# A change to a kernel

A Trainium2 kernel in raw Bass. Each change is traced through the code before it is run; then its result is given, and at the end why.

## The inputs

The reference program's inputs, by name, type and shape:

~~~text
L0_attn_x: float32 [4, 512, 256]
L0_attn_wq: float32 [256, 256]
L0_attn_bq: float32 [256]
L0_attn_wk: float32 [256, 256]
L0_attn_bk: float32 [256]
L0_attn_wv: float32 [256, 256]
L0_attn_bv: float32 [256]
L0_attn_wg: float32 [256, 256]
L0_attn_bg: float32 [256]
L0_attn_wo: float32 [256, 256]
L0_attn_bo: float32 [256]
L0_attn_gn_w: float32 [256]
L0_attn_gn_b: float32 [256]
L0_attn_gamma: float32 [16]
L0_ffn_gate_kernel: float32 [256, 8]
L0_ffn_w0_kernel: float32 [8, 256, 512]
L0_ffn_w1_kernel: float32 [8, 256, 512]
L0_ffn_wo_kernel: float32 [8, 512, 256]
L0_c: float32 [4, 256]
L0_wmod: float32 [256, 1536]
~~~

## The kernel

This version passes the check below. Parts that the changes do not touch are left out, as marked.

~~~python
from contextlib import ExitStack
import concourse.bass as bass
from concourse import mybir
F32 = mybir.dt.float32
F32R = mybir.dt.float32r
I32 = mybir.dt.int32
U32 = mybir.dt.uint32
ALU = mybir.AluOpType
ACT = mybir.ActivationFunctionType
AX = mybir.AxisListType
P = 128
B, S, D = 4, 512, 256
H, DH = 16, 16
FT = D // P
# ... lines 15 to 31 left out
PAIRS = 4
SETS = 2
def front_items():
    per_batch = [("hT0", "act"), ("hT1", "act"), ("q0", "act"), ("q1", "act"), ("k0", "act"), ("k1", "act"),
                 ("v01", "dve"), ("kd01", "dve"), ("kd23", "dve"), ("v23", "dve"), ("g0", "act"), ("g1", "act")]
    per_batch += [(f"s{u}{j}", "dve") for u in range(SETS) for j in range(PAIRS)]
# ... lines 38 to 40 left out
def tail_items():
    items = []
    for b in range(B + 1):
        if b >= 2:
            items.append((b - 2, "rank", "dve"))
        if b >= 1:
            items += [(b - 1, n, "dve") for n in ("gn", "wo01", "wo23")]
        if b == B - 1:
            items.append((b, "counts", "dve"))
# ... lines 50 to 57 left out
class Ring:
# ... lines 59 to 69 left out
    def drains(self, b, name):
        return self.drain_of(self.place[b, name])
# ... lines 72 to 74 left out
def adaln_block(nc, x, wq, bq, wk, bk, wv, bv, wg, bg, wo, bo, gn_w, gn_b, gamma,
                gate_k, w0, w1, wo_e, c, wmod, out):
    ctx = ExitStack()
    with ctx:
# ... lines 79 to 106 left out
        dmask = sb("dmask", [P, PAIRS, FT, 2, CH])
# ... lines 108 to 124 left out
        sm = sb("sm", [P, SETS, PAIRS, 2, FT, 2, CH])
# ... lines 126 to 180 left out
        front = Ring(front_items(), ps[2:6], sem("front_full"), {"act": sem("front_act"), "dve": sem("front_dve")})
        tail = Ring(tail_items(), ps[6:8], sem("tail_full"), {"act": sem("tail_act"), "dve": sem("tail_dve")})
# ... lines 183 to 199 left out
        gn_stat, gn_full, gn_dev, gn_ab, ro_ready, prod_ready = sems(
            "gn_stat gn_full gn_dev gn_ab ro_ready prod_ready")
# ... lines 202 to 205 left out
        pad_ready, pad_early, pad_out, tls_ready, table_pe, tab_ready = sems(
            "pad_ready pad_early pad_out tls_ready table_pe tab_ready")
# ... lines 208 to 219 left out
        def run_steps(eng, step, first=0):
# ... lines 221 to 223 left out
            eng.wait_ge(tab_ready, 4)
# ... lines 225 to 253 left out
        def wait(eng, pair):
            if pair is not None:
                eng.wait_ge(pair[0], pair[1])
# ... lines 257 to 264 left out
        def _(sp):
# ... lines 266 to 292 left out
            def store_x(b, done_sem):
                wait(sp, tail.drains(b, "wo23"))
# ... lines 295 to 321 left out
            sp.wait_ge(tab_ready, 2)
# ... lines 323 to 339 left out
            sp.wait_ge(tab_ready, 4)
# ... lines 341 to 354 left out
        def _(pool):
# ... lines 356 to 393 left out
            def group_power(b):
                wait(pool, tail.drains(b, "gn"))
# ... lines 396 to 400 left out
                g.tensor_tensor(qd[:, ft, :].rearrange("p (c n) -> p c n", c=NCH),
                                qT[:, ft, :].rearrange("p (c n) -> p c n", c=NCH),
                                qdec[:, ft, 0:CH].unsqueeze(1).broadcast_to([P, NCH, CH]),
                                ALU.mult).then_inc(qd_ready, 1)
            def modulate(b):
                hv = h2[:, :, 0:D]
                pool.wait_ge(sbcb_in, 16 * (b + 1))
                pool.wait_ge(tail.full, tail.filled(b, "h2T1"))
                g.tensor_tensor(hv, hv, sbcb[:, D:2 * D].unsqueeze(1).broadcast_to([P, NC, D]),
                                ALU.mult).then_inc(h2m_ready, 1)
                pool.wait_ge(h2m_ready, b + 1)
                g.tensor_tensor(hv, hv, sbcb[:, 0:D].unsqueeze(1).broadcast_to([P, NC, D]),
                                ALU.add).then_inc(h2_ready, 1)
            def scale_wo(b):
                if b:
                    pool.wait_ge(tail.full, tail.filled(b - 1, "wo23"))
                pool.wait_ge(ga_in[b % 2], 16 * (b // 2 + 1))
                g.tensor_tensor(wob[:, :, :], wo_s[:, :, :], ga_bc[:, b % 2:b % 2 + 1, :].broadcast_to([P, FT, D]),
                                ALU.mult).then_inc(wob_ready, 1)
            def add_bias(b):
                bog = ga_bc[:, b % 2:b % 2 + 1, :]
                pool.wait_ge(wob_ready, b + 1)
                g.tensor_tensor(bog, bog, bo_bc[:, :].unsqueeze(1), ALU.mult).then_inc(bog_ready, 1)
                xb = xs[:, NC * b:NC * b + NC, :]
                pool.wait_ge(xn_ready, NC * b + NC)
                pool.wait_ge(bog_ready, b + 1)
                g.tensor_tensor(xb, xb, bog.broadcast_to([P, NC, D]), ALU.add).then_inc(x1_ready, 1)
            def scatter(b, tiles):
                if 0 in tiles:
                    settle(pool, [(idx_ready, b + 1), (row_ready, b + 1), (gb_rows, 16 * NC * (b + 1)),
                                  (h2_ready, b + 1)], pool_passed)
                for t in tiles:
                    for k in range(TOPK):
                        g.indirect_dma_start(routed, bass.IndirectOffsetOnAxis(ap=idx[:, k, t:t + 1], axis=0),
                                             h2[:, t, :], None).then_inc(scattered, 16)
            pool.sem_inc(added_ok, 4)
            pool.wait_ge(const_ready, CONSTS)
            first_scale(0)
            for b in range(B):
                p = b - 1
                if p >= 0:
                    group_power(p)
                decay_q(b, 0)
                decay_q(b, 1)
                if p >= 1:
                    scatter(p - 1, range(NC))
                if p >= 0:
                    second_scale(p)
                if b == 0:
                    for later in range(1, B):
                        first_scale(later)
                    pool.wait_ge(wo_in, 16 * 2)
                scale_wo(b)
                add_bias(b)
                if p >= 0:
                    modulate(p)
            group_power(B - 1)
            scatter(B - 2, range(NC))
            second_scale(B - 1)
            def weights_lo(i, s):
                e = pool.value_load(table(i)[0:1, 1, bass.ds(i, 1)], min_val=0, max_val=E - 1)
                pool.wait_ge(w_hi_ready[1], i + (1 - EARLY))
                g.tensor_tensor(w_lo[1], expert_up(e, 1), w_hi[1].bitcast(F32), ALU.subtract)\
                    .then_inc(w_lo_ready[1], 1)
            def add_rows(i, s, first=False):
                if not first:
                    pool.wait_ge(added, 16 * i)
                    pool.sem_inc(added_ok, 1)
                settle(pool, [(y_done, i + 3)], pool_passed)
                g.indirect_dma_start(out, bass.IndirectOffsetOnAxis(
                    ap=meta[s % 4][:, TOK - D:TOK - D + 1].bitcast(I32), axis=0), ey[s % 2], None,
                    compute_op=ALU.add).then_inc(added, 16)
                if not (isinstance(i, int) and not EARLY <= i + 3 < N_TILES):
                    weights_lo(i + 3, s + 3)
            pool.wait_ge(x2_out, 16 * (B - 1))
            pool.wait_ge(prod_ready, FT * B)
            g.memset(tmpl, 0.0).then_inc(tmpl_zero, 1)
            pool.wait_ge(tmpl_zero, 1)
            g.iota(tmpl[:, TOK:TOK + 1].bitcast(I32), [[0, 1]], base=NTOK, channel_multiplier=1).then_inc(tmpl_ready, 1)
            for i in range(EARLY):
# ... lines 481 to 488 stand in the diff
            loops = (N_TILES - 3 - EARLY) // 4
            with pool.Fori(0, loops) as j:
                for s in range(EARLY, EARLY + 4):
                    add_rows(4 * j + s, s)
            for i in range(EARLY + 4 * loops, N_TILES):
                add_rows(i, i)
        @block.scalar
        def _(act):
            a = nc.scalar
            act.wait_ge(c_in, 16)
            a.activation(c_t, c_s, ACT.Tanh, scale=0.5).then_inc(tanh_c, 1)
            act.dma_start(bq_s[:, :], col(bq)).then_inc(bq_in, 16)
            for s, v in ((bk_s, bk), (bg_s, bg), (gnw_s, gn_w), (gnb_s, gn_b)):
                act.dma_start(s[:, :], col(v)).then_inc(small_in, 16)
            act.dma_start(bv_bc[:, :], bv.partition_broadcast(P)).then_inc(small_in, 16)
            act.dma_start(bo_bc[:, :], bo.partition_broadcast(P)).then_inc(small_in, 16)
            act.dma_start(gam_bc[:, :], gamma.partition_broadcast(P)).then_inc(small_in, 16)
            for ft in range(FT):
                act.dma_start(gcol[:, ft:ft + 1], gamma[ft * HPT:(ft + 1) * HPT].unsqueeze(1).unsqueeze(2)
                              .broadcast_to([HPT, DH, 1])).then_inc(small_in, 16)
            def normed(b):
                act.wait_ge(shift1, b + 1)
                if b:
                    act.wait_ge(tail.full, tail.filled(b - 1, "stO"))
                for t in range(NC):
                    i = NC * b + t
                    a.activation(xn[:, t, :], tile_of_x(i), ACT.Identity, scale=rs1[:, i:i + 1],
                                 bias=nmr1[:, i:i + 1]).then_inc(xn_ready, 1)
            def features(b):
                for ft in range(FT):
                    act.wait_ge(front.full, front.filled(b, f"hT{ft}"))
                    a.activation(hT[:, ft, :], front.bank(b, f"hT{ft}")[:, :], ACT.Identity,
                                 scale=ca1T[:, ft, b:b + 1], bias=saT[:, ft, b:b + 1])\
                        .then_inc(front.drained["act"], 1)
            def queries(b):
                for ft in range(FT):
                    act.wait_ge(front.full, front.filled(b, f"q{ft}"))
                    src = front.bank(b, f"q{ft}")[:, :]
                    a.activation(qT[:, ft, :], src, ACT.Identity, bias=bq_s[:, ft:ft + 1]).then_inc(qt_ready, 1)
                    for q in range(2):
                        last = a.activation(qeo[:, ft, :, q, :], src.rearrange("p (c n) -> p c n", c=NCH),
                                            ACT.Identity, scale=par[:, q:q + 1], bias=bqp[:, q, ft:ft + 1])
                    last.then_inc(front.drained["act"], 1)
            def keys(b, ft):
                act.wait_ge(front.full, front.filled(b, f"k{ft}"))
                a.activation(kT[:, ft, :], front.bank(b, f"k{ft}")[:, :], ACT.Identity,
                             bias=bk_s[:, ft:ft + 1]).then_inc(front.drained["act"], 1)
            def gate(b, ft):
                act.wait_ge(front.full, front.filled(b, f"g{ft}"))
                a.activation(z[:, ft, :], front.bank(b, f"g{ft}")[:, :], ACT.Identity,
                             bias=bg_s[:, ft:ft + 1]).then_inc(z_ready, 1)
                a.activation(th[:, ft, :], front.bank(b, f"g{ft}")[:, :], ACT.Tanh, scale=0.5,
                             bias=bgh_s[:, ft:ft + 1]).then_inc(z_ready, 1)
                act.wait_ge(z_ready, 2 * (FT * b + ft + 1))
                act.sem_inc(front.drained["act"], 1)
            def group_normed(b):
                act.wait_ge(gn_ab, b + 1)
                for ft in range(FT):
                    for r in range(2):
                        a.activation(ro[:, ft, :].rearrange("p (t r n) -> p t r n", r=2, n=CH)[:, :, r, :],
                                     ret_of(r, ft), ACT.Identity, scale=gA[:, ft:ft + 1],
                                     bias=gB[:, ft:ft + 1]).then_inc(ro_ready, 1)
            def h2_features(b, tiles=range(FT)):
                for ft in tiles:
                    act.wait_ge(tail.full, tail.filled(b, f"h2T{ft}"))
                    a.activation(h2T[b][:, ft, :], tail_bank(b, f"h2T{ft}")[:, :], ACT.Identity,
                                 scale=cb1T[:, ft, b:b + 1], bias=sbT[:, ft, b:b + 1]).then_inc(tail.drained["act"], 1)
            def second_normed(b):
                act.wait_ge(shift2, b + 1)
                if b:
                    act.wait_ge(scattered, SCATTERS * b)
                for t in range(NC):
                    a.activation(h2[:, t, 0:D], tile_of_x(NC * b + t), ACT.Identity, scale=rs2[:, t:t + 1],
                                 bias=nmr2[:, t:t + 1]).then_inc(h2n_ready, 1)
            def top_tanh(b):
                act.wait_ge(vd_ready, b + 1)
                a.activation(vt[:, :], vd[:, :], ACT.Tanh, scale=0.5).then_inc(vt_ready, 1)
            normed(0)
            act.wait_ge(modT_ready, 2)
            features(0)
# ... lines 569 to 605 left out
            def weights_hi(i, s, which):
                if isinstance(i, int) and i == EARLY:
                    act.wait_ge(tab_ready, 4)
# ... lines 609 to 613 left out
            def act_step(i, s, between=None):
                if not (isinstance(i, int) and not 0 <= i - 1 < N_TILES):
                    turn_back(i - 1, s - 1)
                if between is not None:
                    between()
# ... lines 619 to 629 left out
            act_step(3, 3, between=lambda: h2_features(b, [1]))
# ... lines 631 to 633 left out
        def _(dve):
# ... lines 635 to 641 left out
                def wait(self):
                    dve.wait_ge(self.s, self.k)
# ... lines 644 to 747 left out
            def states(b):
# ... lines 749 to 761 left out
                wait(dve, tail.drains(b, "stO"))
# ... lines 763 to 769 left out
            def masks(b, u):
                if u:
                    dve.wait_ge(z_done, FT * b + (1 if b == B - 1 else FT))
                for j in range(PAIRS):
# ... lines 774 to 798 left out
            def group_scale(b):
                dve.wait_ge(grstd, b + 1)
                tl.link(v.scalar_tensor_tensor(out=gA[:, :], in0=grs[:, :], scalar=0.5, in1=gnw_s[:, :],
                                               op0=ALU.mult, op1=ALU.mult))
                tl.link(v.tensor_tensor(gt[:, :], gav[:, :, 0], gA[:, :], ALU.mult))
                v.tensor_tensor(gB[:, :], gnb_s[:, :], gt[:, :], ALU.subtract).then_inc(gn_ab, 1)
            def gated(b):
                dve.wait_ge(z_done, FT * b + FT)
                for ft in range(FT):
                    dve.wait_ge(ro_ready, 2 * FT * b + 2 * ft + 2)
# ... lines 809 to 811 left out
            def attention_out(b):
                dve.wait_ge(x1_ready, b + 1)
                for n, t0 in (("wo01", 0), ("wo23", 2)):
# ... lines 815 to 818 left out
                    wait(dve, tail.drains(b, n))
# ... lines 820 to 826 left out
            def choose_top(b):
                wait(dve, tail.drains(b, "logits"))
# ... lines 829 to 863 left out
            def rows_of_tokens(b):
                wait(dve, tail.drains(b, "rank"))
# ... lines 866 to 887 left out
            def tiles_before(rnd):
                table_full(rnd, 1, "counts")
                ins = v.tensor_scalar(cnti[:, :], table_ps(rnd, "counts")[0:E, 0:1], float(P - 1) * rnd, None, ALU.add)
                if rnd:
                    tb.link(ins)
                else:
                    ins.then_inc(tail.drained["dve"], 1)
                    wait(dve, tail.drains(B - 1, "counts"))
# ... lines 896 to 898 left out
            def tile_columns(rnd):
# ... lines 900 to 904 left out
                else:
                    ins.then_inc(tail.drained["dve"], 1)
                    wait(dve, tail.drains(B - 1, "firsts"))
# ... lines 908 to 922 left out
            def table_rows(rnd):
# ... lines 924 to 928 left out
                v.tensor_scalar(tabi[rnd][:, 0, lo:hi], src[0:1, 128 + lo:128 + hi], float(PAD_ROW), None,
                                ALU.add).then_inc(tab_ready, 1)
                ins = v.tensor_copy(tabi[rnd][:, 1, lo:hi], src[0:1, 128 + N_TILES + lo:128 + N_TILES + hi])
                if rnd:
                    ins.then_inc(tab_ready, 1)
                else:
                    ins.then_inc(tail.drained["dve"], 1)
                    wait(dve, tail.drains(B - 1, "fold"))
                    dve.sem_inc(tab_ready, 1)
                dve.wait_ge(tab_ready, 2 * rnd + 2)
            for b in range(B):
                p, last = b - 1, b == B - 1
                if p >= 0:
# ... lines 942 to 946 left out
                    if p >= 1:
                        rows_of_tokens(p - 1)
                    if last:
                        tiles_of_experts(0)
                    group_scale(p)
                    gated(p)
                rows_v(b, "v01", 0)
                if p >= 0:
                    attention_out(p)
                if last:
                    tiles_before(0)
                rows_k(b)
                rows_v(b, "v23", 2)
                fr.wait()
                if b == 0:
                    first_stats(1)
                states(b)
                if last:
                    tile_columns(0)
                if b == 0:
                    first_stats(2)
                gates(b, 0)
                masks(b, 0)
                if last:
                    table_rows(0)
                else:
                    gates(b, 1)
                if b == 0:
                    first_stats(3)
                masks(b, 1)
                if p >= 0:
                    take_logits(p)
                    choose_top(p)
                    choose_places(p)
                    choose_weights(p)
            def take_rows(i, s):
                dve.wait_ge(rt_full, i + 1)
                turned = ps[4][:, 0:D].rearrange("p (k n) -> p k n", k=FT)
                if early(i):
                    v.tensor_copy(rT[s % 2], turned).then_inc(rt_dve, 1)
                else:
                    v.tensor_copy(rT_hi[s % 2], turned).then_inc(rt_hi, 1)
                    dve.wait_ge(rt_hi, i + (1 - EARLY))
                    v.tensor_tensor(rT_lo[s % 2], turned, rT_hi[s % 2].bitcast(F32), ALU.subtract).then_inc(rt_dve, 1)
                dve.wait_ge(added_ok, i + 1)
                v.tensor_copy(meta[s % 4][:, :].bitcast(I32), rows[s % 2][:, D:ROW].bitcast(I32)).then_inc(row_used, 1)
            def silu_mul(i, s):
                dve.wait_ge(th_done, i + 1)
                v.scalar_tensor_tensor(out=eth[s % 2], in0=eth[s % 2], scalar=1.0, in1=up_ps[s % 2][0][:, :],
                                       op0=ALU.add, op1=ALU.mult).then_inc(in_done, 1)
            def hidden(i, s):
                dve.wait_ge(up1_full, i + 1)
                dve.wait_ge(in_done, 2 * i + 5)
                dve.wait_ge(it_full, i + 1)
                v.tensor_tensor(ein[s % 2], eth[s % 2], up_ps[s % 2][1][:, :], ALU.mult).then_inc(in_done, 1)
            def weighted(i, s):
                e = dve.value_load(table(i)[0:1, 1, bass.ds(i, 1)], min_val=0, max_val=E - 1)
                dve.wait_ge(dn_full, i + 3)
                dve.wait_ge(added_ok, i + 3)
                v.scalar_tensor_tensor(out=ey[s % 2], in0=down_ps,
                                       scalar=meta[s % 4][:, bass.ds(e, 1)], in1=meta[s % 4][:, GB - D:META],
                                       op0=ALU.mult, op1=ALU.mult).then_inc(y_done, 1)
            def weights_lo(i, s):
                e = dve.value_load(table(i)[0:1, 1, bass.ds(i, 1)], min_val=0, max_val=E - 1)
                dve.wait_ge(w_hi_ready[0], i + (1 - EARLY))
                v.tensor_tensor(w_lo[0], expert_up(e, 0), w_hi[0].bitcast(F32), ALU.subtract)\
                    .then_inc(w_lo_ready[0], 1)
            def dve_step(i, s, hidden_made=False):
                const = isinstance(i, int)
                if not hidden_made and not (const and not 0 <= i - 1 < N_TILES):
                    hidden(i - 1, s - 1)
                if not (const and not 0 <= i - 2 < N_TILES):
                    weighted(i - 2, s - 2)
                if not (const and not 0 <= i + 1 < N_TILES):
                    take_rows(i + 1, s + 1)
                if not (const and not 0 <= i < N_TILES):
                    silu_mul(i, s)
                if not (const and not EARLY <= i + 1 < N_TILES):
                    weights_lo(i + 1, s + 1)
            b = B - 1
# ... lines 1027 to 1046 stand in the diff
                dve_step(i, i, hidden_made=i == 2)
                if i == 3:
                    take_logits(b)
                    choose_top(b)
                    choose_places(b)
                    choose_weights(b)
                elif i == 4:
                    places(b)
                    rows_of_tokens(b)
                    tiles_of_experts(1)
                elif i == 5:
                    tiles_before(1)
                elif i == 6:
                    tile_columns(1)
                elif i == 7:
                    table_rows(1)
            run_steps(dve, dve_step, first=8)
        @block.tensor
        def _(pe):
            mm, tr = nc.tensor.matmul, nc.tensor.transpose
            pe.wait_ge(silu_ready, 1)
            pe.wait_ge(const_ready, CONSTS)
            for k in range(FT):
                last = tr(ps[4][:, k * B:(k + 1) * B], c_t[:, k * P:(k + 1) * P], ident[0:B, 0:B])
            last.then_inc(setup_pe, 1)
            pe.wait_ge(silu_ready, 2)
            pe.wait_ge(wmod_in, 16)
            def mod_columns(u, at):
                for m in range(FT):
                    for k in range(FT):
                        last = mm(ps[5][:, (u * FT + m) * B:(u * FT + m + 1) * B],
                                  wmod_s[:, k, at * D + m * P:at * D + (m + 1) * P], siluT[:, k, 0:B],
                                  start=k == 0, stop=k == FT - 1)
                return last
            mod_columns(0, 0)
            mod_columns(1, 1).then_inc(setup_pe, 1)
            pe.wait_ge(modT_ready, 2)
            def turn_x(b):
                for ft in range(FT):
                    n = f"hT{ft}"
                    if ft == 0:
                        pe.wait_ge(xn_ready, NC * b + NC)
                    wait(pe, front.free(b, n))
                    for t in range(NC):
                        last = tr(front.bank(b, n)[:, t * P:(t + 1) * P], xn[:, t, ft * P:(ft + 1) * P], ident[:, :])
                    last.then_inc(front.full, 1)
            def project(b, w, s, ft):
                n = f"{w}{ft}"
                wait(pe, front.free(b, n))
                for k in range(FT):
                    last = mm(front.bank(b, n)[:, :], s[:, k, ft * P:(ft + 1) * P], hT[:, k, :],
                              start=k == 0, stop=k == FT - 1)
                last.then_inc(front.full, 1)
            def rows_k(b):
                wait(pe, front.drains(b, "k1"))
                for n, c0 in (("kd01", 0), ("kd23", 2)):
                    wait(pe, front.free(b, n))
                    for c in range(2):
                        for ft in range(FT):
                            last = tr(front.bank(b, n)[:, c * D + ft * P:c * D + (ft + 1) * P],
                                      kT[:, ft, (c0 + c) * P:(c0 + c + 1) * P], ident[:, :])
                    last.then_inc(front.full, 1)
            def rows_v(b, n, t0):
                wait(pe, front.free(b, n))
                for t in range(2):
                    for k in range(FT):
                        last = mm(front.bank(b, n)[:, t * D:(t + 1) * D], hT[:, k, (t0 + t) * P:(t0 + t + 1) * P],
                                  wv_s[:, k, :], start=k == 0, stop=k == FT - 1)
                last.then_inc(front.full, 1)
            def state_parts(b):
                wait(pe, front.drains(b, "kd23"))
                wait(pe, front.drains(b, "v23"))
                for n in ("stE", "stO"):
                    wait(pe, tail_free(b, n))
                for t in range(NC):
                    for ft in range(FT):
                        for r in range(2 if t < NC - 1 else 1):
                            for j in range(PAIRS):
                                at = (ft * NC + t) * 2 * DH
                                last = mm(tail.bank(b, "stO" if r else "stE")[32 * j:32 * j + 32, at:at + 2 * DH],
# ... lines 1127 to 1146 left out
            def from_states(b):
                pe.wait_ge(qd_ready, FT * b + FT)
                pe.wait_ge(state_ready, b + 1)
                pe.wait_ge(ro_ready, 2 * FT * b)
                for c in range(1, NCH):
                    r, t = c % 2, c // 2
                    for ft in range(FT):
                        for j in range(PAIRS):
# ... lines 1155 to 1158 left out
            def values(b, u):
                wait(pe, front.drains(b, f"s{u}{PAIRS - 1}"))
                for t in range(2):
                    for i in range(FT):
                        for q in range(2):
                            for r in range(2):
# ... lines 1165 to 1167 left out
                                for j in range(PAIRS):
# ... lines 1169 to 1174 left out
            def average(b):
                pe.wait_ge(gn_stat, b + 1)
                wait(pe, tail_free(b, "gn"))
                mm(tail.bank(b, "gn")[:, 0:2 * FT], blkavg[:, :], gmv[:, :, :].rearrange("p k m -> p (k m)"),
                   start=True, stop=True).then_inc(gn_full, 1)
            def average_dev(b):
                pe.wait_ge(gn_dev, b + 1)
                mm(tail.bank(b, "gn")[:, 8:8 + FT], blkavg[:, :], gd2[:, :], start=True, stop=True)\
                    .then_inc(tail.full, 1)
            def out_rows(b):
                pe.wait_ge(wob_ready, b + 1)
                pe.wait_ge(prod_ready, FT * b + FT)
                for n, t0 in (("wo01", 0), ("wo23", 2)):
                    wait(pe, tail_free(b, n))
                    for t in range(2):
                        for k in range(FT):
                            last = mm(tail.bank(b, n)[:, t * D:(t + 1) * D], ro[:, k, (t0 + t) * P:(t0 + t + 1) * P],
                                      wob[:, k, :], start=k == 0, stop=k == FT - 1)
                    last.then_inc(tail.full, 1)
# ... lines 1194 to 1201 left out
            def router(b):
                wait(pe, tail_free(b, "logits"))
                wait(pe, tail.drains(b, "h2T1"))
# ... lines 1205 to 1215 left out
            def counts(rnd):
                if rnd:
                    pe.wait_ge(pad_ready, 1)
                    dst, full = table_ps(1, "counts"), table_pe
                else:
                    pe.wait_ge(pad_early, 1)
                    wait(pe, tail_free(B - 1, "counts"))
                    dst, full = table_ps(0, "counts"), tail.full
                rows_so_far = carry[:, 0, :] if rnd else carry_early[:, :]
                mm(dst[0:E, 0:1], rows_so_far, ident[:, 0:1], start=True, stop=True).then_inc(full, 1)
            def firsts(rnd):
                pe.wait_ge(tls_ready, 2 * rnd + 1)
                if rnd:
                    dst, full = table_ps(1, "firsts"), table_pe
                else:
                    wait(pe, tail_free(B - 1, "firsts"))
                    dst, full = table_ps(0, "firsts"), tail.full
                mm(dst[0:E, 1:2], tri[0:E, 0:E], tls[:, :], start=True, stop=True).then_inc(full, 1)
            def fold(rnd):
                pe.wait_ge(tls_ready, 2 * rnd + 2)
                if rnd:
                    dst, full = table_ps(1, "fold"), table_pe
                else:
                    wait(pe, tail_free(B - 1, "fold"))
                    dst, full = table_ps(0, "fold"), tail.full
                mm(dst[0:1, 128:128 + 2 * N_TILES], ones[0:E, 0:1], tab[:, :, :].rearrange("e a n -> e (a n)"),
                   start=True, stop=True).then_inc(full, 1)
            def turn_rows(i, s):
                pe.wait_ge(row_in[s % 2], 16 * row_loads(i, s))
                if not (isinstance(i, int) and i < 1):
                    pe.wait_ge(rt_dve, i)
                for k in range(FT):
                    last = tr(ps[4][:, k * P:(k + 1) * P], rows[s % 2][:, k * P:(k + 1) * P], ident[:, :])
                last.then_inc(rt_full, 1)
            turn_x(0)
            for k in range(FT):
                for m in range(4):
                    last = mm(ps[6][32 * m:32 * m + 32, 0:D], siluT[:, k, :],
                              wmod_s[:, k, 2 * D + m * D:2 * D + (m + 1) * D],
                              start=k == 0, stop=k == FT - 1, skip_group_check=True)
            mod_columns(2, 3)
            mod_columns(3, 4).then_inc(setup_pe, 1)
            pe.wait_ge(w_in, 16 * 4)
            for b in range(B):
                p, final = b - 1, b == B - 1
                wait(pe, front.drains(b, "hT1"))
                project(b, "q", wq_s, 0)
                if b == 0:
                    pe.wait_ge(mod2_ready, 2)
                project(b, "q", wq_s, 1)
                if p >= 1:
                    rank(p - 1)
                if p >= 0:
                    average(p)
                project(b, "k", wk_s, 0)
                if p >= 0:
                    average_dev(p)
                project(b, "k", wk_s, 1)
                rows_v(b, "v01", 0)
                if p >= 0:
                    out_rows(p)
                if final:
                    counts(0)
                rows_k(b)
                rows_v(b, "v23", 2)
                project(b, "g", wg_s, 0)
                if b == 0:
                    pe.wait_ge(setup_done, 1)
                    pe.wait_ge(wo_in, 16 * 2)
                state_parts(b)
                if not final:
                    project(b, "g", wg_s, 1)
                scores(b, 0, range(PAIRS))
                if final:
                    firsts(0)
                from_states(b)
                if final:
                    fold(0)
                if p >= 0:
                    turn_h2(p)
                scores(b, 1, (0, 1))
                scores(b, 1, (2, 3))
                if p >= 0:
                    router(p)
# ... lines 1300 to 1309 stand in the diff
            def up_early(i, s, e, which, done):
                for k in range(FT):
                    last = mm(up_ps[s % 2][which][:, :], rT[s % 2][:, k, :],
                              weights(e, (which * FT + k) * F, F), start=k == 0, stop=k == FT - 1)
                last.then_inc(done, 1)
            def up(i, s, which, done):
                dst = up_ps[s % 2][which][:, :]
                pe.wait_ge(w_hi_ready[which], i + (1 - EARLY))
                for k in range(FT):
                    mm(dst, rT_hi[s % 2][:, k, :], w_hi[which][:, k * F:(k + 1) * F], start=k == 0, stop=False)
                    mm(dst, rT_lo[s % 2][:, k, :], w_hi[which][:, k * F:(k + 1) * F], start=False, stop=False)
                pe.wait_ge(w_lo_ready[which], i + (1 - EARLY))
                for k in range(FT):
                    last = mm(dst, rT_hi[s % 2][:, k, :], w_lo[which][:, k * F:(k + 1) * F],
                              start=False, stop=k == FT - 1)
                last.then_inc(done, 1)
            def turn_hidden(i, s):
                pe.wait_ge(in_done, 2 * i + 6)
                pe.wait_ge(it_act, i + 1)
                for k in range(KF):
                    last = tr(ps[5][:, k * P:(k + 1) * P], ein[s % 2][:, k * P:(k + 1) * P], ident[:, :])
                last.then_inc(it_full, 1)
            def down(i, s):
                e = pe.value_load(table(i)[0:1, 1, bass.ds(i, 1)], min_val=0, max_val=E - 1)
                pe.wait_ge(it_act, i + 2)
                pe.wait_ge(y_done, i + 2)
                for k in range(KF):
                    last = mm(down_ps, eit[s % 2][:, k, :], weights(e, 2 * FT * F + k * D, D),
                              start=k == 0, stop=k == KF - 1)
                last.then_inc(dn_full, 1)
            def upward(i, s, e, which, full):
                if early(i):
                    up_early(i, s, e, which, full)
                else:
                    up(i, s, which, full)
            def pe_step(i, s, between=None, before_second=None, before_down=None):
                e = None
                const = isinstance(i, int)
                here = not (const and i >= N_TILES)
                before = not (const and not 0 <= i - 1 < N_TILES)
                if here:
                    if early(i):
                        e = pe.value_load(table(i)[0:1, 1, bass.ds(i, 1)], min_val=0, max_val=E - 1)
                    pe.wait_ge(rt_dve, i + 1)
                    pe.wait_ge(in_done, 2 * i + 2)
                    upward(i, s, e, 0, up0_full)
                if between is not None:
                    between()
                if before:
                    turn_hidden(i - 1, s - 1)
                if not (const and i + 1 >= N_TILES):
                    turn_rows(i + 1, s + 1)
                if before_second is not None:
                    before_second()
                if here:
                    upward(i, s, e, 1, up1_full)
                if before_down is not None:
                    before_down()
                if before:
                    down(i - 1, s - 1)
            b = B - 1
            pe.wait_ge(we_in, 16 * 3 * E)
            pe.sem_inc(it_full, 2)
            pe.sem_inc(dn_full, 2)
# ... lines 1374 to 1389 stand in the diff
_INS = ["attn_x", "attn_wq", "attn_bq", "attn_wk", "attn_bk", "attn_wv", "attn_bv", "attn_wg", "attn_bg", "attn_wo",
        "attn_bo", "attn_gn_w", "attn_gn_b", "attn_gamma", "ffn_gate_kernel", "ffn_w0_kernel", "ffn_w1_kernel",
        "ffn_wo_kernel", "c", "wmod"]
def kernel(**inputs):
    import numpy as _np
    import concourse.bacc as _bacc
    from concourse import mybir as _mybir
    from concourse.bass_utils import run_bass_kernel_spmd as _run
    nc = _bacc.Bacc("TRN2", target_bir_lowering=False, num_devices=1)
    arrays, args = {}, []
    for name in _INS:
        a = _np.ascontiguousarray(inputs[f"L0_{name}"])
        arrays[f"in_{name}_dram"] = a
        args.append(nc.dram_tensor(f"in_{name}_dram", a.shape, _mybir.dt.from_np(a.dtype), kind="ExternalInput").ap())
    o = nc.dram_tensor("out_0_dram", [NTOK + P, D], F32, kind="ExternalOutput").ap()
    adaln_block(nc, *args, o)
    r = _run(nc, [arrays], core_ids=[0])
    return r.results[0]["out_0_dram"][:NTOK].reshape(B, S, D)
~~~

## The check

Each version is built for the chip and then run in the instruction-level simulator with its race detector on. The run must end, and the outputs must be finite and agree with the reference within bounds. A version can fail by a data race, a semaphore race, a deadlock, NaN or inf, wrong values, a read of memory that it has not written, or a refusal by the build. The simulator fills memory that was never written with NaN and refuses most reads of bytes that still belong to an earlier tile.

## Change 1, to the kernel above

~~~diff
--- before.py
+++ after.py
@@ -481,8 +481,8 @@
                 add_rows(i, i, first=i == 0)
                 if i == 2:
                     modulate(B - 1)
-                if i in (4, 5):
-                    scatter(B - 1, (2 * i - 8, 2 * i - 7))
+                if i in (2, 3):
+                    scatter(B - 1, (2 * i - 4, 2 * i - 3))
                 if i == EARLY - 4:
                     pool.wait_ge(tab_ready, 4)
             pool.wait_ge(x2_last, 16)
@@ -1027,20 +1027,20 @@
             dve.sem_inc(row_used, 2)
             dve.sem_inc(in_done, 4)
             dve.sem_inc(y_done, 2)
-            take_rows(0, 0)
             group_stats(b)
             group_center(b)
+            take_rows(0, 0)
             places(b - 1)
             gates(b, 1)
             group_variance(b)
+            group_scale(b)
             rows_of_tokens(b - 1)
-            group_scale(b)
             take_rows(1, 1)
             silu_mul(0, 0)
             gated(b)
             hidden(0, 0)
+            silu_mul(1, 1)
             attention_out(b)
-            silu_mul(1, 1)
             take_rows(2, 2)
             hidden(1, 1)
             for i in range(2, 8):
@@ -1300,10 +1300,6 @@
                 values(b, 0)
                 if not final:
                     turn_x(b + 1)
-                else:
-                    pe.wait_ge(tab_ready, 2)
-                    wait(pe, front.drains(b, f"s1{PAIRS - 1}"))
-                    turn_rows(0, 0)
                 values(b, 1)
             def weights(e, o, n):
                 return we[:, bass.ds(e, 1), o:o + n].rearrange("p a n -> p (a n)")
@@ -1374,16 +1370,19 @@
             project(b, "g", wg_s, 1)
             rank(b - 1)
             average(b)
+            pe.wait_ge(tab_ready, 2)
+            wait(pe, front.drains(b, f"s1{PAIRS - 1}"))
+            turn_rows(0, 0)
             pe_step(0, 0, before_second=lambda: average_dev(b))
-            out_rows(b)
             def banks_drained():
                 wait(pe, front.drains(b, "g1"))
-            pe_step(1, 1, between=banks_drained, before_down=lambda: wait(pe, tail.drains(b, "wo23")))
+            pe_step(1, 1, between=banks_drained, before_second=lambda: out_rows(b),
+                    before_down=lambda: wait(pe, tail.drains(b, "wo23")))
             pe_step(2, 2)
             pe_step(3, 3, between=lambda: turn_h2(b, [0]), before_second=lambda: turn_h2(b, [1]),
                     before_down=lambda: router(b))
             pe_step(4, 4, between=lambda: rank(b))
-            pe_step(5, 5, between=lambda: counts(1))
+            pe_step(5, 5, before_down=lambda: counts(1))
             pe_step(6, 6, between=lambda: firsts(1))
             pe_step(7, 7, between=lambda: fold(1))
             run_steps(pe, pe_step, first=8)
~~~

### Trace

1. The hunks, in order:
 - Pool, early loop: `scatter(B - 1, ...)` moves from trips 4 and 5 to trips 2 and 3. It touches `routed`, `h2`, `idx`, `scattered`.
 - DVE, last-batch prologue: `take_rows(0, 0)` goes after `group_center(b)`, `group_scale(b)` goes before `rows_of_tokens(b - 1)`, and `silu_mul(1, 1)` goes before `attention_out(b)`.
 - PE, end of the batch loop: the block with `tab_ready` 2, the `s13` drain and `turn_rows(0, 0)` is removed. It reappears after `average(b)`.
 - PE, early steps: `out_rows(b)` moves from between steps 0 and 1 into step 1 as `before_second`. `counts(1)` moves from `between` to `before_down` of step 5.

2. Scatter indices. Trip 2 gives (0, 1) and trip 3 gives (2, 3). Old trips 4 and 5 gave the same tiles. Tile 0 is still in the first call, so `settle` runs there.

3. Does Pool now block in trip 2 on something that needs Pool's later trips? `settle` needs `idx_ready` and `row_ready` at 4; DVE's `rows_of_tokens(b)`, the likely source of `idx_ready`, follows `dve_step(4)`. That step runs `weighted(2)`, which wants `added_ok` 5, and `take_rows(5)`, which wants 6. `added_ok` starts at 4 and each `add_rows(i)` with i >= 1 adds one before its `y_done` wait, so trip 2 has already made it 6. `add_rows(2)` waits `y_done` 5, which is 2 plus `weighted(0..2)`, from inside `dve_step(4)`. `take_rows(6)`, wanting 7, comes only in `dve_step(5)`, after `rows_of_tokens(b)`. No printed cycle. SP's issue point for `gb_rows` is in lines left out.

4. `turn_rows(0, 0)` in its new place. It writes `ps[4][:, 0:256]`. The front ring uses `ps[2:6]` with 20 items a batch. If the left-out lines put the last batch's `g1` at its end, as the PE order does, `s13` is place 78, slot 2, `ps[4]`, and `g1` is place 79, slot 3, `ps[5]`. Both waits moved with the block, so `ps[4]` is drained first. DVE runs `group_stats`, `group_center`, then `take_rows(0)`; PE runs `average`, then `turn_rows(0)`. The orders agree.

5. Tail ring order. PE still fills rank(b-1), gn (`average_dev`), wo01, wo23, h2T0, h2T1, logits, rank, so the counts behind `tail.filled` keep their order. `counts(1)` uses `table_ps(1, ...)` and `table_pe`, and still precedes `firsts(1)` in step 6.

6. Does step 1 with `out_rows` inside it hang? PE: `upward(1,...,0)`, the g1 drain, `turn_hidden(0)` on `in_done` 6 (4 plus `silu_mul(0)` and `hidden(0)`), `turn_rows(2)`, then `out_rows` on `prod_ready`. DVE: `silu_mul(0)`, `gated`, `hidden(0)`, `silu_mul(1)`, `attention_out`. `silu_mul(1)` wants `th_done` 2, whose matmul is already issued. `down(0)` waits for wo23's drain by `attention_out`, after `out_rows`. Printed waits close. ACT's placement of `second_normed(b)` against the second tanh is left out, so a hang there stays open.

7. What else did `out_rows` guard where it stood? Its first two lines are `pe.wait_ge(wob_ready, b + 1)` and `pe.wait_ge(prod_ready, FT * b + FT)`, the latter 8 for b = 3. `prod_ready` appears to be raised by `gated`, which waits `ro_ready` up to `2 * FT * b + 2 * ft + 2`, i.e. 16. `ro_ready` is raised by ACT's `group_normed`, which reads `ret_of(r, ft)` from PSUM. So before the change, PE entered step 1 only after every `ret_of` read of the last batch.

8. Do the banks of step 1 overlap `ret_of`? The definitions of `up_ps` and `ret_of` are left out, but printed use narrows them. `front.bank(...)[:, :]` is a whole 512-column bank, and `up_ps[s % 2][which][:, :]` is used in the same form, where narrower views such as `ps[4][:, 0:D]` are sliced. That makes four banks for `up_ps`. `ps[4]` is taken by `turn_rows` and `ps[5]` by `turn_hidden`. The tail still uses `ps[6:8]` during these steps, and `before_down` shows `down_ps` there. `up_ps` is therefore `ps[0:4]`. `ret_of` has four views of 256 columns (2 r by 2 ft, filling `ro`'s 512 columns per ft), two full banks. Front owns 2 to 5 and tail 6 and 7, so these are `ps[0]` and `ps[1]`.

9. Which parity holds them? In the passing version `pe_step(0)` writes both banks of `up_ps[0]` with no wait on `ro_ready` or `prod_ready`; `average_dev` waits only `gn_dev`, which precedes `gn_ab`. Had `up_ps[0]` been `ps[0:2]`, that version would already collide. So `up_ps[1]` is `ps[0:2]`, the banks that the old `out_rows` guarded.

10. Is `upward(1, 1, e, 0, ...)` still ordered after `group_normed(b)`? Its waits are `pe.wait_ge(rt_dve, 2)` and `pe.wait_ge(in_done, 4)`. `in_done` has 4 from `dve.sem_inc(in_done, 4)` alone. `rt_dve` 2 is raised by `take_rows(1, 1)`, which wants `rt_full` 2 and `added_ok` 2. On DVE it precedes `gated(b)`, the first wait on `ro_ready`. `banks_drained` and `turn_hidden(0)` stand after the first `upward`. Nothing on PE waits for the ACT reads.

11. The timing. `group_scale(b)` raises `gn_ab` 4, releasing four 256-column activations on ACT. DVE then does `rows_of_tokens(b-1)` and `take_rows(1)` without looking at ACT, and PE may start writing a bank that ACT is reading. The Trainium skill's PSUM page says TensorE writing and ScalarE reading one bank and quadrant at once is a collision that the hardware does not arbitrate. Even when times miss, a write after an unordered read remains. `upward(1,...,1)` on the other bank comes after `out_rows` and is ordered.

12. Weighing. Scatter and the table moves hold on the printed waits; a hang through ACT's unseen order is only possible. The missing order between `group_normed(B-1)` and the first matmuls of step 1 exists on every schedule, subject to the bank deduction in steps 8 and 9. The forecast is a race on a PSUM bank.

Verdict before the run: it fails with a data race (chance of passing: 9 in 100).

### Result

The version failed with a data race.

~~~text
PsumBankConflict: PSUM bank conflict (core 0): PE WRITE(ps0) and the earlier Activation READ(ps0) both use PSUM bank 0, partitions 0-31, and nothing orders them: the earlier instruction is Activation instruction #121 and engine PE is only synchronized with Activation instructions through #117.
Prior Instruction I-1380 : ACT Activation out=[dt.float32@sm_set+1536:[[4096, 128], [128, 4], [1, 64]]] in=[dt.float32@ps0_set+256:[[512, 128], [1, 256]], dt.float32@gB_set+1:[[2, 128], [1, 1]], dt.float32@gA_set+1:[[2, 128], [1, 1]], 0] func=ActivationFunctionType.Identity  update:S[ro_ready]++1
Current Instruction I-4873 :  PE Matmult out=[dt.float32@ps0_set:[[512, 128], [1, 512]]] in=[dt.float32@we_set:R[PE_tmp_4871][[24576, 128], [1, 512]], dt.float32@xn_set+512:[[1024, 128], [1, 128]]] start_tensor_calc=True stop_tensor_calc=False tile_size=(128, 128) tile_position=(0, 0) 
~~~

## Trying a fix

Steps 7 to 11 of the trace found this fault. The message's PE write of `ps0` is the first `upward` of `pe_step(1, 1, ...)`; Activation #121 is `group_normed`'s `ft = 1`, `r = 0` read, while PE knows only #117. PE needs `ro_ready` at `2 * FT * B`, 16, before that step.

~~~diff
--- before.py
+++ after.py
@@ -1375,4 +1375,5 @@
             turn_rows(0, 0)
             pe_step(0, 0, before_second=lambda: average_dev(b))
+            pe.wait_ge(ro_ready, 2 * FT * B)
             def banks_drained():
                 wait(pe, front.drains(b, "g1"))
~~~

Each `group_normed` raises `ro_ready` by four, so 16 counts every read of both banks. The old `out_rows` waited for more at this place, so the new wait should not close a cycle. `out_rows` stays inside step 1. The remaining risk is in left-out lines: `second_normed(b)` on ACT could wait ahead of the second tanh, or `eit` could share storage with something `out_rows` reads, since `turn_hidden(0)` now precedes it. Passing is more likely than not. Chance of passing: 71 in 100.

The patched version passed the check.

The run confirms that the added wait orders step 1 after the ACT reads; it was simulated, so the patched version was not run on a chip. The patch cures the fault. It keeps `out_rows` inside step 1. The forecast's "waited for more at this place" rests on the left-out line that raises `prod_ready`. Neither feared risk, ACT's order or `eit` storage, showed.

## Why change 1 failed

A matmul may write a PSUM bank and quadrant that another engine reads only when it is ordered after those reads, for example by a wait on PE that counts them or through a chain of waits on other engines. Before the change, the `prod_ready` wait in `out_rows(b)` likely gave step 1 that order through `gated(b)`; the line that raises it is left out. The added wait is a cure because its increments ride on the reading activations.

A chip would be exposed too. The Trainium skill's PSUM page says TensorE and ScalarE on one bank and quadrant are not arbitrated and give an error or wrong data, and the matmul may overwrite unread values.

The trace in hindsight. Steps 7 and 10 decided it, and both hold as far as printed lines go; step 7's link from `gated` to `prod_ready` is unseen.

Steps 8 and 9 placed `up_ps[1]` and `ret_of` in `ps[0:2]` by deduction. The message confirms `ps0`; the placement of `ps[1]` is not shown. Step 4 rested on a left-out ring order.

The hang left open in step 6 does not occur in the patched version, which keeps `out_rows` inside step 1. Its ACT order was never printed.

To carry over. When a block is moved later on one engine's queue, list its semaphore waits and check whether the instructions now ahead of it relied on those waits for their order against another engine's or a DMA's accesses to the same memory. In PSUM, accesses by two engines to one bank and quadrant count as the same memory.
